# A change to a kernel

A Trainium2 kernel in raw Bass. Each change is traced through the code before it is run; then its result is given, and at the end why.

## The inputs

From the reference program:

~~~python
kernel_name = 'mk_conv_preact_d2_conv_nchw512_r4_0d3fc5'
~~~

The reference program's inputs, by name, type and shape:

~~~text
x: float32 [16, 128, 16, 16]
L0_conv_g_norm: float32 [128]
L0_conv_q_w1: float32 [128, 128]
L0_conv_q_dw: float32 [128, 1, 3, 3]
L0_conv_k_w1: float32 [128, 128]
L0_conv_k_dw: float32 [128, 1, 3, 3]
L0_conv_v_w1: float32 [128, 128]
L0_conv_v_dw: float32 [128, 1, 3, 3]
L0_conv_out_w: float32 [128, 128]
L0_conv_g_out: float32 [128]
L1_conv_w_qkv: float32 [384, 128]
L1_conv_w_dw: float32 [384, 1, 5, 5]
L1_conv_w_pw: float32 [384, 8, 1, 1]
L1_conv_w_proj: float32 [128, 256]
L1_conv_bn_gamma: float32 [128]
L1_conv_bn_beta: float32 [128]
L1_conv_bn_mean: float32 [128]
L1_conv_bn_var: float32 [128]
~~~

## The kernel

This version passes the check below. Parts that the changes do not touch are left out, as marked.

~~~python
from contextlib import ExitStack
import concourse.bass as bass
from concourse import mybir
F32 = mybir.dt.float32
F32R = mybir.dt.float32r
I32 = mybir.dt.int32
ALU = mybir.AluOpType
ACT = mybir.ActivationFunctionType
AX = mybir.AxisListType
P = 128
C = 128
B, HH, WW = 16, 16, 16
NPOS = HH * WW
PAIRS = B // 2
PC = 2 * NPOS
XL, XH = 4, 4
CG = 8
NG = 3 * C // CG
GT = C // CG
NQ = 4
QC = C // NQ
NS = NG // 2
TS = GT // 2
HC = C // 2
UC = NS * CG
# ... lines 26 to 29 left out
QN = B * HH // XQ
# ... lines 31 to 41 left out
QPAIRS = TS // 2
SINGLE_SETS = 2
# ... lines 44 to 52 left out
def conv_blocks_kernel(nc, x, g_norm, q_w1, q_dw, k_w1, k_dw, v_w1, v_dw, out_w, g_out,
                       w_qkv, w_dw, w_pw, w_proj, bn_gamma, bn_beta, bn_mean, bn_var, out):
    ctx = ExitStack()
    with ctx:
        def sb(name, shape, dt=F32):
            return ctx.enter_context(nc.sbuf_tensor(name, shape, dt))
        def sem(name):
            return ctx.enter_context(nc.semaphore(name))
        xin = sb("xin", [P, B * NPOS])
        half0 = xin[:, :].rearrange("p (i n) -> p i n", i=PAIRS)
        xres = sb("xres", [P, PAIRS, PC])
        cpos0 = sb("cpos0", [P, PAIRS * XL * C])
        tband = sb("tband", [P, TSLOTS, K1 * 3 * QC])
        taps = sb("taps", [P, NS * K1 * PITCH])
        ring_v = sb("ring_v", [P, 2, 2, XL * NQ, QC + 1])
        ctxm = sb("ctxm", [P, 2, 2, C + NH1])
        n0, n1 = (2 * PAD + NG * ks * PITCH for ks in (K0, K1))
        zrow0 = cpos0[0:CG, 0:n0]
        zrow1 = xres[0:CG].rearrange("p i n -> p (i n)")[:, 0:n1]
        dwst1 = cpos0[0:CG, n0:n0 + NG * K1 * K1]
# ... lines 73 to 78 stand in the diff
        w1t = sb("w1t", [P, 3 * C])
        wpt = sb("wpt", [P, 2, C])
        w1q = sb("w1q", [P, C])
        pw = sb("pw", [P, NS, CG])
        ident = sb("ident", [P, P])
        mean4 = sb("mean4", [P, P])
        mask16 = sb("mask16", [P, P])
        mask8 = sb("mask8", [P, P])
        mask_c = sb("mask_c", [P, CG])
        row_edge = sb("row_edge", [P, 2])
        mask_b = sb("mask_b", [P, 2])
# ... lines 90 to 111 left out
        rings = sb("rings", [P, 5, 2, PC])
        ring_a, ring_b, ring_c, ring_d, ring_e = (rings[:, n] for n in range(5))
        staging = rings[:, 3:5].rearrange("p r s n -> p (r s n)")
        wst = [staging[:, n * C:(n + 1) * C] for n in range(10)]
        wproj = staging[:, 7 * C:9 * C]
        pwrep = staging[:, 10 * C:13 * C].rearrange("p (t x c) -> p t x c", t=3, x=WW)
        pwst = staging[:, 13 * C:13 * C + 3 * CG].rearrange("p (t c) -> p t c", t=3)
        with nc.sbuf_tensor("cin", [P, NC, XH, XQ, CHUNK, QN], F32) as cin:
            pass
        cpos1 = sb("cpos1", [P, PAIRS * XL * C])
        cpos2 = sb("cpos2", [P, PAIRS * XL * C])
        half1 = sb("half1", [P, 2, PC])
        rest = sb("rest_of_cin", [P, NS * XH * B * HH - 2 * PAIRS * XL * C - 2 * PC])
        cpos = [t[:, :].rearrange("p (i x c) -> p i x c", i=PAIRS, x=XL) for t in (cpos0, cpos1, cpos2)]
        banks = ctx.enter_context(nc.psum_tensor("bank", [P, 8, 512], F32))
        bank = [banks[:, n, :] for n in range(8)]
# ... lines 128 to 163 left out
        s_tb = sem("band_ready")
        s_da = sem("odd_quads_of_first_quarters")
        s_dc = sem("other_chunks_odd_quads_of_third_quarter")
        s_oddp = sem("last_odd_quads_copied_by_gpsimd")
        s_odd = sem("last_odd_quads_copied_by_engines")
        s_db = [sem(f"last_odd_quads_of_chunk{n}") for n in range(NC)]
        s_grp = sem("conv_sets_done")
        s_ce = sem("conv_banks_free")
        s_qm = sem("a_q_max_ready")
        s_qs = sem("a_q_shifted")
        s_qe = sem("a_q_exp")
# ... lines 175 to 180 stand in the diff
        s_kt = sem("a_k_back_transposed")
        s_kp = sem("a_k_pos_major")
        s_vm = sem("a_v_masked")
        s_cx = sem("a_ctx_done")
        s_cm = sem("a_ctx_masked")
        s_o = sem("a_attn_done")
        s_th = sem("a_tanh_ready")
        s_sl = sem("a_silu_ready")
        s_pr = sem("a_proj_done")
        s_zt = sem("a_z_transposed")
        s_x1 = sem("x1_ready")
# ... lines 192 to 203 left out
        s_qc1 = sem("b_q_channel_major")
        s_num = sem("b_attn_done")
        s_div = sem("b_attn_divided")
        s_ot = sem("b_attn_transposed")
        s_half = sem("b_attn_channel_major")
        s_xb = sem("c_residual_biased")
        s_fin = sem("b_proj_done")
        s_y = sem("y_natural")
        s_out = [sem(f"out_stored_{n}") for n in ("even", "odd")]
        block = ctx.enter_context(nc.Block())
        def xg_slot(i):
# ... lines 215 to 220 stand in the diff
        def tile(t, xl):
            return t[:, xl * P:(xl + 1) * P]
        def image(t, b):
            return t.rearrange("p (n y b) -> p n y b", b=2, y=HH)[:, :, :, b]
        def image3(t, b):
            return t.rearrange("p (l h y b) -> p l h y b", l=XL, h=XH, b=2)[:, :, :, :, b]
        def natural(t):
            return t.rearrange("p (y h l) -> p l h y", h=XH, l=XL)
        def over_quarters(t):
            return t.unsqueeze(1).broadcast_to([P, NQ, QC])
        def by_quarter(t):
            return t.rearrange("p (h e) -> p h e", h=NQ)
        def quad(n):
            return slice(QC * n, QC * (n + 1))
        def heads_q(n):
            return cpos[0][:, :, :, quad(n)].rearrange("p i x (h d) -> p (i x) h d", d=HD0)
        def over_heads(t, n):
            return t[:, n].unsqueeze(3).broadcast_to([P, PAIRS * XL, 2, HD0])
        def half(n):
            return slice(HC * n, HC * (n + 1))
# ... lines 241 to 243 left out
        def unit(n):
            return banks[:, 2 * n:2 * n + 2, :].rearrange("p b n -> p (b n)").rearrange("p (l z) -> p l z", l=XL)
        def set_banks(n):
            if n >= 2 * NS - SINGLE_SETS:
                return 2 * ((NS // 2 + n - (2 * NS - SINGLE_SETS) - SINGLE_SETS // 2) % 4)
            return 2 * (n % 4 if n < NS else n // 2 % 4)
        def paired(n):
            return NS <= n < 2 * NS - SINGLE_SETS
        def blocks(t):
            return t.rearrange("p (x c) -> p x c", c=QC)
        def odd_quads(queue, g, r, to, q, done, c0=0, c1=NC):
            frm = to - 1 if r == 0 else (to + 1) % XH
            queue.dma_start(cin[quad(2 * g + r), c0:c1, to, q],
                            cin[quad(2 * g + 1 - r), c0:c1, frm, q]).then_inc(done, 16)
# ... lines 258 to 260 left out
        def copied_odd_quads(i, to, g, r):
            frm = to - 1 if r == 0 else (to + 1) % XH
# ... lines 263 to 265 left out
        def _(sp):
            for n in range(4):
                sp.dma_start(xin[:, n * 1024:(n + 1) * 1024].rearrange("p (b n) -> p b n", b=4),
                             x[4 * n:4 * n + 4].rearrange("b c h w -> c b (h w)")).then_inc(s_x[n], 16)
            sp.dma_start(staging[:, 4 * C:7 * C].rearrange("p (t c) -> p t c", t=3),
                          w_qkv.rearrange("(t p) c -> p t c", t=3)).then_inc(s_w, 16)
            sp.dma_start(wproj, w_proj).then_inc(s_w, 16)
            sp.dma_start(pwst, w_pw.rearrange("(t p) c h w -> p t (c h w)", t=3)).then_inc(s_w, 16)
            for n, vec in enumerate((g_out, bn_gamma, bn_beta, bn_mean, bn_var)):
                sp.dma_start(vecs[:, n + 1:n + 2], vec.rearrange("(c a) -> c a", a=1)).then_inc(s_w, 16)
            sp.wait_ge(s_z0, 1)
            sp.dma_start(rows0, zrow0).then_inc(s_r0, 16)
            sp.wait_ge(s_z1, 1)
            sp.dma_start(rows1, zrow1).then_inc(s_r1, 16)
            def spread(rows, ks, done):
                size = NS * ks * PITCH
                for g in range(2):
                    for r in range(2):
                        for l in range(XL):
                            o = PAD + g * size + ks // 2 - 2 - l + 4 * (1 - r)
                            at = QC * (2 * g + r) + CG * l
                            sp.dma_start(taps[at:at + CG, 0:size], rows[:, o:o + size]).then_inc(done, 16)
            def odd_quads_of_block(b):
                for q in range(XQ - 1):
                    sp.wait_ge(s_cin, 2 * PAIRS * b + 4 * (q + 1))
                    for done, c0, c1 in ((s_da, 0, 1), (s_dc, 1, NC)) if q == XQ - 2 else ((s_da, 0, NC),):
                        for to in (1, 3):
                            for g, r in GR:
                                odd_quads(sp, g, r, to, q, done, c0, c1)
                sp.wait_ge(s_cin, 2 * PAIRS * (b + 1))
                for r in range(2 * b):
                    both_odd_quads(sp, 0, r, 0)
                for c in range(1, NC):
                    for g, r in GR:
                        both_odd_quads(sp, g, r, c)
# ... lines 301 to 306 stand in the diff
            odd_quads_of_block(1)
            for m in range(QPAIRS):
                sp.wait_ge(s_qev, m + 1)
                rows = q_rows[m].rearrange("(z h g o) n -> h g z o n", h=2, g=2, o=CG)
                for h in range(2):
                    for g in range(2):
                        sp.dma_start(rows[h, g], q_staging(m)[half(h), g]).then_inc(s_qrow, 16)
                sp.wait_ge(s_qrow, 16 * 4 * (m + 1))
                to = q_channels[quad(m)].rearrange("p l h n -> p l (h n)")
                for r, h0, h1 in ((1, 1, 3), (0, 0, 1), (0, 3, 4)):
                    f = B * HH * (h0 == 3)
                    frm = q_rows[m, P * r:P * (r + 1)].rearrange("(l c) n -> c l n", c=QC)[:, :, f:f + (h1 - h0) * B * HH]
                    sp.dma_start(to[:, :, h0 * B * HH:h1 * B * HH], frm).then_inc(s_qch, 16)
            for i in range(PAIRS):
                for b in range(2):
                    sp.wait_ge(s_y, 2 * i + b + 1)
                    sp.dma_start(out[2 * i + b].rearrange("c h w -> c (h w)"),
                                 ring_b[:, i % 2, b * NPOS:(b + 1) * NPOS]).then_inc(s_out[i % 2], 16)
            for n in range(2):
                sp.wait_ge(s_out[n], 16 * PAIRS)
        @block.gpsimd
        def _(pool):
# ... lines 329 to 352 left out
            def tap_rows():
# ... lines 354 to 359 left out
                rows = zrow1[:, PAD:PAD + NG * K1 * PITCH].rearrange("c (g t s k n) -> c g t s k n", g=2, t=3, s=TS,
                                                                    k=K1)
                src = dwst1.rearrange("c (s g t k n) -> c g t s k n", s=TS, g=2, t=3, k=K1)
# ... lines 363 to 400 left out
            def band(n, ks, weight):
                if n >= TSLOTS:
                    pool.wait_ge(s_grp, n - TSLOTS + 1)
                src = taps[:, 0:NS * ks * PITCH].rearrange("p (s k n) -> p s k n", s=NS, k=ks)[:, n % NS]
                dst = tband[:, n % TSLOTS, 0:ks * 3 * QC].rearrange("p (k v z) -> p k v z", k=ks, v=3)[:, :, 0]
                g.tensor_tensor(out=dst.rearrange("p k (x o) -> p k x o", o=CG),
                                in0=src[:, :, 0:XL].unsqueeze(3).broadcast_to([P, ks, XL, CG]),
                                in1=weight.unsqueeze(1).unsqueeze(1).broadcast_to([P, ks, XL, CG]),
# ... lines 409 to 431 left out
            pool.wait_ge(s_t0, 16 * WW)
# ... lines 433 to 439 left out
                if m >= 0 and m % 2 == 0 and m // 2 < NQ:
                    q_shift(m // 2)
                m = n - 16
                if m >= 0 and m % 2 == 0 and m // 2 < NQ:
                    q_scale(m // 2)
            def mask_v(i, ready, values=None):
                values = blocks(cpos[2][:, i].rearrange("p x c -> p (x c)")) if values is None else blocks(values)
                for b in range(2):
                    last = g.tensor_scalar(ring_v[:, i % 2, b, :, 0:QC], values, mask_b[:, b:b + 1], 1.0,
                                           ALU.mult, ALU.mult)
                last.then_inc(ready, 1)
# ... lines 451 to 457 stand in the diff
                        pool.wait_ge(s_cx, step - 1)
                    mask_v(step, s_vm)
                if step == PAIRS + 1:
                    gn_of_lot(0)
                if step == PAIRS + 3:
                    gn_of_lot(1)
                if 0 <= step - 4 < PAIRS:
                    layernorm(PAIRS + step - 4)
            for i in range(PAIRS):
                if i == 3:
                    gn_of_lot(2)
                pool.wait_ge(s_vr, 2 * (i + 1))
                pool.wait_ge(s_cx, PAIRS) if i < 2 else pool.wait_ge(s_kv, i - 1)
                mask_v(i, s_v1, ring_b[:, i % 2, :])
                if i == 2:
                    pool.wait_ge(s_t1, 16 * WW)
                    pool.wait_ge(s_wte, 2)
                if 0 <= i - 2 < TSLOTS:
# ... lines 476 to 482 stand in the diff
        @block.scalar
        def _(act):
            a = nc.scalar
            for n, w in enumerate((q_w1, k_w1, v_w1, out_w)):
                act.dma_start(wst[n], w).then_inc(s_w0, 16)
            act.dma_start(vecs[:, 0:1], g_norm.rearrange("(c a) -> c a", a=1)).then_inc(s_w0, 16)
            for t, w in enumerate((q_dw, k_dw, v_dw)):
                n = GT * K0 * K0
                act.dma_start(dwst0[:, t * n:(t + 1) * n].rearrange("c (g k) -> c g k", g=GT),
                              w.rearrange("(g c) a h w -> c g (a h w)", c=CG)).then_inc(s_dw, 16)
            act.dma_start(dwst1.rearrange("c (g k) -> c g k", g=NG),
                          w_dw.rearrange("(g c) a h w -> c g (a h w)", c=CG)).then_inc(s_dw, 16)
            act.wait_ge(s_ident, 1)
            a.activation(kneg[:, 0:1], ident[:, 0:1], ACT.Exp)
# ... lines 497 to 500 left out
            def normed(n, src, dst):
                act.wait_ge(s_ln, n + 1)
                for xl in range(XL):
                    last = a.activation(tile(dst, xl), tile(src, xl), ACT.Identity,
                                        scale=ln_s[:, n % 2, xl:xl + 1], bias=ln_b[:, n % 2, xl:xl + 1])
                last.then_inc(s_nrm, 1)
            def xg(i):
                if i >= 2:
                    act.wait_ge(s_xgt, i - 1)
                for b in range(2 if i else 1):
                    n = 2 * i + b
                    last = a.activation(image3(ring_a[:, i % 2, :], b), natural(xin[:, n * NPOS:(n + 1) * NPOS]),
# ... lines 513 to 518 left out
            def xn(i):
# ... lines 520 to 522 left out
                a.copy(ring_c[:, i % 2, :], bank[2][:, :]).then_inc(s_xn, 1)
# ... lines 524 to 547 left out
            for h, r in GR:
                to_quad, from_quad = copied_odd_quads(PAIRS - 2, 1, h, r)
                a.copy(to_quad, from_quad).then_inc(s_odd, 1)
# ... lines 551 to 553 left out
            for r in range(2):
                to_quad, from_quad = copied_odd_quads(PAIRS - 1, 3, 0, r)
                a.copy(to_quad, from_quad).then_inc(s_odd, 1)
            act.wait_ge(s_wt, 2)
            a.copy(w1t[:, :].rearrange("p (t h e) -> p h t e", t=3, e=HD1),
                   bank[4][:, 0:3 * C].rearrange("p (h t e) -> p h t e", t=3, e=HD1))
            a.copy(w1q[:, :].rearrange("p (g s e) -> p g s e", g=2, e=HD1),
                   bank[4][:, 0:3 * C].rearrange("p (s g t e) -> p g s t e", g=2, t=3, e=HD1)[:, :, :, 0])
            for g in range(2):
                last = a.copy(pw[half(g), :, :].rearrange("p (t s) o -> p t s o", t=3),
                                  bank[5][half(g), 0:3 * C].rearrange("p (s g t o) -> p g t s o", s=TS, g=2, t=3)[:, g])
            last.then_inc(s_wte, 1)
            def residual(i):
                for b in range(2):
# ... lines 568 to 579 stand in the diff
                    a.activation(heads_q(m // 2), heads_q(m // 2), ACT.Exp).then_inc(s_qe, 1)
            def k_exp(i):
                act.wait_ge(s_kn, i + 1)
                if i >= 2:
# ... lines 584 to 590 stand in the diff
                act.wait_ge(s_kq, i + 1)
                if i >= 3:
                    act.wait_ge(s_o, i - 2)
                a.copy(q_slot(i), bank[1][:, :]).then_inc(s_qc, 1)
            def k_out(i):
                act.wait_ge(s_kt, i + 1)
                if i >= 2:
                    act.wait_ge(s_cx, i - 1)
                a.copy(ring_c[:, i % 2, :], bank[2][:, :]).then_inc(s_kp, 1)
            def tanh(i):
                act.wait_ge(s_o, i + 1)
# ... lines 602 to 610 left out
            def xg1(i):
# ... lines 612 to 614 left out
                elif i >= 3:
                    act.wait_ge(s_qkv, 2 * (PAIRS + i - 2))
                    act.wait_ge(s_qp, i - 2)
                for b in range(2):
                    n = 2 * i + b
                    last = a.activation(image(xg_slot(i), b), image(xres[:, i, :], b),
                                        ACT.Identity, scale=gn_s[:, n:n + 1], bias=gn_b[:, n:n + 1])
                last.then_inc(s_xg1, 1)
            def front1(i):
                act.wait_ge(s_cx, PAIRS) if i < 2 else act.wait_ge(s_kv, i - 1)
                act.wait_ge(s_o, PAIRS) if i < 2 else act.wait_ge(s_v1, i - 1)
                for n in range(2):
                    act.wait_ge(s_cin, 2 * (PAIRS + i) + n + 1)
                    at = slice(n * PC // 2, (n + 1) * PC // 2)
# ... lines 629 to 631 left out
                    a.copy(ring_b[:, i % 2, at].rearrange("p (l c) -> p l c", l=XL),
                           ps[:, :, 2 * HC:3 * HC]).then_inc(s_vr, 1)
            def raw_q_out(i):
                act.wait_ge(s_qp, i + 1)
                act.wait_ge(s_pr, PAIRS) if i < 2 else act.wait_ge(s_num, i - 1)
                a.activation(ring_d[:, i % 2, :].rearrange("p (b n y) -> p b n y", b=2, y=HH),
                             bank[4][:, :].rearrange("p (n y b) -> p b n y", b=2, y=HH), ACT.Relu).then_inc(s_q1, 1)
            def second_q_out(m):
                act.wait_ge(s_grp, NS + 2 * m + 2)
                if m >= 2:
                    act.wait_ge(s_qrow, 16 * 4 * (m - 1))
                n = set_banks(NS + 2 * m)
                a.copy(q_staging(m), banks[:, n:n + 2, :]).then_inc(s_qev, 1)
            def q_out1(n):
                if n == 0:
                    act.wait_ge(s_qch, 16 * 3 * QPAIRS)
                act.wait_ge(s_num, PAIRS + n - 1)
                frm = q_channels[:, :, :, n * 2 * HH:(n + 1) * 2 * HH].rearrange("p l h (y b) -> p b (l h) y", b=2)
                for b in range(2):
                    last = a.activation(ring_d[:, n % 2, b * NPOS:(b + 1) * NPOS].rearrange("p (x y) -> p x y", y=HH),
                                        frm[:, b], ACT.Relu)
                last.then_inc(s_qc1, 1)
            def half_out(i):
                act.wait_ge(s_ot, i + 1)
# ... lines 656 to 662 stand in the diff
                if 0 <= step - 3 < PAIRS:
# ... lines 664 to 669 stand in the diff
                if n == -2:
                    xg1(0)
                    xg1(1)
                if n >= 1 and n + 2 < PAIRS:
                    xg1(n + 2)
                if 0 <= n + 1 < PAIRS:
                    front1(n + 1)
                if n == 0:
                    xg1(2)
                if 0 <= n < PAIRS:
                    raw_q_out(n)
                if n == PAIRS - 2:
                    last_odd_quads_of_block1()
                if 0 <= n - 4 < TSLOTS:
                    edges(NS + n - 4, K1)
                if n == PAIRS + 1:
                    second_q_out(0)
                    for k in range(2):
# ... lines 688 to 694 stand in the diff
                if n >= TSLOTS + 2:
                    edges(NS + n, K1)
                if n in (TSLOTS + 1, TSLOTS + 3, TSLOTS + 5):
                    second_q_out((n - TSLOTS + 1) // 2)
                if n >= 2 * TS + TSLOTS:
                    k_relu(n - 2 * TS - TSLOTS)
            for i in range(PAIRS - TSLOTS, PAIRS):
                k_relu(i)
            act.wait_ge(s_fold, 2)
            for i in range(PAIRS):
                last = a.activation(xres[:, i, :], xres[:, i, :], ACT.Identity, bias=bn_bias[:, :])
            last.then_inc(s_xb, 1)
            def half1_out(i):
# ... lines 708 to 710 left out
                a.copy(half1[:, i % 2, :], bank[7][:, :]).then_inc(s_half, 1)
            act.wait_ge(s_grp, 2 * NS)
# ... lines 713 to 718 left out
        def _(dve):
# ... lines 720 to 725 left out
            def small_masks():
                v.tensor_reduce(mask_c[:, :], ident[:, :].rearrange("p (j o) -> p o j", o=CG), op=ALU.add, axis=AX.X)
                link(v.tensor_reduce(mask_b[:, :], ident[:, :].rearrange("p (h y b) -> p b h y", h=XH, b=2),
# ... lines 729 to 737 left out
            def spread_pointwise():
                dve.wait_ge(s_w, 16 * 8)
                for t in range(3):
                    last = v.tensor_copy(pwrep[:, t], pwst[:, t, :].unsqueeze(1).broadcast_to([P, WW, CG]))
# ... lines 742 to 758 left out
            def moments(n, src):
                dve.wait_ge(s_xgt, n + 1) if n < PAIRS else dve.wait_ge(s_pr, n - PAIRS + 1)
                for xl in range(XL):
                    last = v.bn_stats(lstats[:, xl, :], tile(src, xl))
# ... lines 763 to 765 left out
                for xl in range(XL):
                    last = v.bn_aggr(lmv[:, n % 2, xl, :], lstats[:, xl, :])
                last.then_inc(s_lmv, 1)
                dve.wait_ge(s_lmv, n + 1)
            def conv_in(n, i, ps):
                o = i % 2 * QN // 2
                v.transpose(cin[:, :, 2 * n, i // 2, :, o:o + QN // 2],
                            ps[:, :, 0:UC].rearrange("p l (s c) -> p s l c", c=CG)).then_inc(s_cin, 1)
# ... lines 774 to 787 left out
            v.tensor_scalar(image3(ring_a[:, 0, :], 1), natural(xin[:, NPOS:2 * NPOS]), gn_s[:, 1:2], gn_b[:, 1:2],
# ... lines 789 to 809 left out
            def conv_out(n):
                dve.wait_ge(s_grp, n + 1)
                for q in range(2):
                    g = 2 * (n % TS) + q
                    to, frm = cpos[n % NS // TS], bank[set_banks(n) + q]
                    if paired(n):
                        for x in range(2):
                            last = v.transpose(to[half(x), :, :, g * CG:(g + 1) * CG],
                                               frm[half(n % 2), x * B * HH:(x + 1) * B * HH])
                    else:
                        last = v.transpose(to[:, :, :, g * CG:(g + 1) * CG], frm[:, 0:B * HH])
                last.then_inc(s_ce, 1)
            def q_max(n):
                dve.wait_ge(s_ce, 2 * n + 2)
                v.tensor_reduce(qmax[:, n], heads_q(n), op=ALU.max, axis=AX.X).then_inc(s_qm, 1)
            def q_sum(n):
                dve.wait_ge(s_qe, n + 1)
# ... lines 827 to 845 stand in the diff
                dve.wait_ge(s_cx, i + 1)
                if i >= 2:
                    dve.wait_ge(s_o, i - 1)
                for b in range(2):
                    last = v.scalar_tensor_tensor(
                        out=by_quarter(ctxm[:, i % 2, b, 0:C]), in0=over_quarters(bank[3][:, b * QC:(b + 1) * QC]),
                        scalar=krec[:, 2 * i + b:2 * i + b + 1], in1=by_quarter(mask16[:, :]),
                        op0=ALU.mult, op1=ALU.mult)
                last.then_inc(s_cm, 1)
            def silu(i):
                dve.wait_ge(s_th, i + 1)
# ... lines 857 to 863 left out
            def x1_stats(i):
                dve.wait_ge(s_x1, i + 1)
                for b in range(2):
                    last = v.bn_stats(gstats[:, 2 * i + b, :], image(xres[:, i, :], b))
# ... lines 868 to 881 left out
            def attn_div(n):
# ... lines 883 to 886 left out
                sums = banks[:, 5:7, 0:2 * (C + NH1)].rearrange("p b (j c) -> p b j c", j=2)[:, :, :, C:C + NH1]
# ... lines 888 to 902 left out
            for step in range(FRONT1 + PAIRS + 1):
# ... lines 904 to 907 left out
                    gn_read_of_lot(1)
                if 0 <= step - 4 < PAIRS:
                    moments(PAIRS + step - 4, bank[5 + step % 2][:, :])
                if step == GN1[0][2] + 1:
                    gn_read_of_lot(0)
                if 0 <= step - 6 < PAIRS:
                    x1_stats(step - 6)
                if 0 <= step - 2 < PAIRS:
                    ctx_mask(step - 2)
                if 0 <= step - 3 < PAIRS:
                    silu(step - 3)
# ... lines 919 to 931 stand in the diff
                        conv_in(p, n + 1, unit(p))
                        if p == 0 and n + 1 == 0:
                            gn_variance_of_lot(1)
                if step == GN1[2][2]:
                    gn_variance_of_lot(2)
                if step == GN1[2][2] + 1:
                    gn_read_of_lot(2)
                if 0 <= n - 1 < PAIRS:
                    kv_mask(n - 1)
# ... lines 941 to 947 stand in the diff
                                       mask_b[:, b:b + 1], None, ALU.mult)
            last.then_inc(s_vfirst, 1)
            def y(i):
                dve.wait_ge(s_fin, i + 1)
                if i >= 2:
                    dve.wait_ge(s_out[i % 2], 32 * (i // 2))
                for b in range(2):
                    v.tensor_tensor(natural(ring_b[:, i % 2, b * NPOS:(b + 1) * NPOS]),
                                    bank[2][:, b * NPOS:(b + 1) * NPOS].rearrange("p (l h y) -> p l h y", l=XL, h=XH),
                                    image3(xres[:, i, :], b), ALU.add).then_inc(s_y, 1)
            dve.wait_ge(s_xb, 1)
# ... lines 959 to 966 left out
        def _(pe):
            t_ = nc.tensor
            def transposes(dst, src):
                for xl in range(XL):
                    last = t_.transpose(tile(dst, xl), src(xl), ident[:, :])
                return last
# ... lines 973 to 981 left out
            def units(n, rows, w, n0):
                for l in range(XL):
                    for g in range(2):
                        for r in range(2):
                            x = (XL * (2 * n + r) - 2 + l) % WW
                            at = x % XL * P + x // XL * QC
                            o = l % 2 * US
                            last = product(bank[n0 + 2 * n + l // 2][quad(2 * g + r), o:o + UC], rows[:, at:at + QC],
                                           w[:, :].rearrange("p (s g c) -> p g s c", g=2, c=CG)[:, g])
# ... lines 991 to 1000 left out
            def back(i):
# ... lines 1002 to 1004 left out
                transposes(bank[2], lambda xl: tile(ring_b[:, i % 2, :], xl)).then_inc(s_nrm_t, 1)
# ... lines 1006 to 1013 left out
            for step in range(PAIRS + 3):
                if step < PAIRS:
# ... lines 1016 to 1021 left out
                    transposes(bank[X_BANKS[i % 3]], lambda xl: tile(ring_a[:, i % 2, :], xl)).then_inc(s_xgt, 1)
# ... lines 1023 to 1032 left out
            pe.wait_ge(s_nrm, PAIRS)
            pe.wait_ge(s_bnw, 1)
            pe.wait_ge(s_w, 16 * 8)
            pe.wait_ge(s_cin, 2 * PAIRS)
            for n in range(3):
                t_.transpose(tile(bank[4], n), wst[4 + n], ident[:, :])
            for n in range(3):
                last = product(tile(bank[5], n), pwrep[:, n].rearrange("p x c -> p (x c)"), ident[:, :])
            last.then_inc(s_wt, 1)
            def conv(n, ks):
                s, band = n % NS, tband[:, n % TSLOTS, :]
# ... lines 1044 to 1052 stand in the diff
                    pe.wait_ge(s_oddp, 4 + 2)
                if n == CHUNK:
                    pe.wait_ge(s_dc, 16 * 8)
                if n in (CHUNK, 2 * CHUNK):
                    pe.wait_ge(s_db[n // CHUNK], 16 * 4)
                for k in order:
                    dy = k - ks // 2
                    lo, hi = max(0, -dy), min(HH, HH - dy)
                    for j in (0, 2, 1, 3):
                        o = (3 * k + VARIANT[j]) * QC
                        for g in range(2):
                            at = quad(j if n < NS else ROW_QUAD[j])
                            dst = bank[set_banks(n) + g][at, 0:B * HH].rearrange("p (q i n) -> p q i n", q=XQ, i=2)
                            src = cin[half(g), s // CHUNK, j, :, s % CHUNK].rearrange("p q (i n) -> p q i n", i=2)
                            last = product(dst[:, :, :, 2 * lo:2 * hi], band[half(g), o:o + QC],
                                           src[:, :, :, 2 * (lo + dy):2 * (hi + dy)],
                                           start=k == order[0], stop=k == order[-1])
                last.then_inc(s_grp, 1)
            def conv_two_sets(m):
                order = [K1 // 2] + [k for k in range(K1) if k != K1 // 2]
                pe.wait_ge(s_tb, NS + 2 * m + 2)
# ... lines 1074 to 1080 stand in the diff
                if 2 * m == CHUNK:
                    pe.wait_ge(s_dc, 2 * 16 * 8)
                if 2 * m % CHUNK == 0:
                    pe.wait_ge(s_db[c], (2 if c else 1) * 16 * 4)
                for k in order:
                    dy = k - K1 // 2
                    lo, hi = max(0, -dy), min(HH, HH - dy)
                    for variant, x0, x1 in ((0, 1, 3), (1, 0, 1), (2, 3, 4)):
                        at = (3 * k + variant) * QC
                        for h in range(2):
                            s = 2 * m + h
                            for g in range(2):
                                o = B * HH * (variant == 2)
                                dst = bank[set_banks(NS + 2 * m) + g][quad(2 * h + (variant == 0)), o:o + (x1 - x0) * B * HH]
                                src = cin[half(g), c, x0:x1, :, s % CHUNK].rearrange("p x q (i n) -> p (x q) i n", i=2)
                                last = product(dst.rearrange("p (x i n) -> p x i n", i=2, n=QN // 2)[:, :, :, 2 * lo:2 * hi],
                                               tband[half(g), s % TSLOTS, at:at + QC],
                                               src[:, :, :, 2 * (lo + dy):2 * (hi + dy)],
# ... lines 1099 to 1122 stand in the diff
            def context(i):
                pe.wait_ge(s_kp, i + 1)
                pe.wait_ge(s_vm, i + 1)
                if i >= 1:
                    pe.wait_ge(s_cm, i)
                for xl in range(XL):
                    for h in range(NQ):
                        last = product(bank[3][quad(h), 0:2 * QC], tile(ring_c[:, i % 2, :], xl)[:, quad(h)],
                                       ring_v[:, i % 2, :, xl * NQ + h, 0:QC], start=xl == 0, stop=xl == XL - 1)
                last.then_inc(s_cx, 1)
            def attend(i):
# ... lines 1134 to 1137 left out
                for b in range(2):
                    last = product(image(bank[4][:, :], b), ctxm[:, i % 2, b, 0:C], image(q_slot(i), b))
                last.then_inc(s_o, 1)
            def project(i):
# ... lines 1142 to 1146 left out
                for xl in range(XL):
                    last = product(tile(bank[5 + i % 2], xl), tile(ring_d[:, i % 2, :], xl), owt[:, :])
                last.then_inc(s_pr, 1)
            def z_transpose(i):
# ... lines 1151 to 1153 left out
                transposes(bank[7], lambda xl: tile(ring_e[:, i % 2, :], xl)).then_inc(s_zt, 1)
            def qkv1(i):
                pe.wait_ge(s_xg1, i + 1)
                if i == 0:
                    pe.wait_ge(s_ke, PAIRS)
# ... lines 1159 to 1170 left out
            def kv_product(n):
                if n < PAIRS:
                    pe.wait_ge(s_vr, 2 * (n + 1))
                else:
                    pe.wait_ge(s_k1, n - PAIRS + 1)
                if n == PAIRS:
                    pe.wait_ge(s_vfirst, 1)
                else:
                    pe.wait_ge(s_v1, n + 1 if n < PAIRS else n)
                if n == 0:
                    pe.wait_ge(s_nrm, 2 * PAIRS)
                else:
                    pe.wait_ge(s_kvm, n)
# ... lines 1184 to 1190 stand in the diff
                            rows, cols = half(q // 2), slice(x * HC + q % 2 * QC, x * HC + q % 2 * QC + QC)
                            k, values = ring_c[rows, n % 2, cols], ring_v[rows, n % 2, :, 2 * x + q % 2, :]
                        else:
                            k, values = cpos[1][:, n - PAIRS, x, quad(q)], ring_v[:, n % 2, :, x * NQ + q, :]
                        to = kv_sums(n).rearrange("p b c -> p (b c)")[quad(q)]
                        last = product(to, k, values, start=x == 0,
                                       stop=x == (2 * XL if n < PAIRS else XL) - 1)
                last.then_inc(s_kv, 1)
            def attend1(n):
                pe.wait_ge(s_kvm, n + 1)
                pe.wait_ge(s_q1, n + 1) if n < PAIRS else pe.wait_ge(s_qc1, n - PAIRS + 1)
# ... lines 1202 to 1210 left out
            def o_transpose(n):
# ... lines 1212 to 1216 left out
                transposes(bank[7], lambda xl: tile(ring_e[:, n % 2, :], xl)).then_inc(s_ot, 1)
            def gn_of_block1(c, k):
                i0, i1, _ = GN1[c]
                if k == 0:
                    pe.wait_ge((s_ke, s_sl, s_x1)[c], PAIRS)
                gn_mean(2 + c, k, 2 * i0, 2 * (i1 - i0), gn_sums[c])
            for step in range(FRONT1 + PAIRS + 2):
                n = step - FRONT1
                if 0 <= step - 6 < PAIRS:
                    z_transpose(step - 6)
                if step == GN1[1][2] + 1:
                    gn_of_block1(1, 1)
                if 0 <= step - 4 < PAIRS:
                    project(step - 4)
                if step == GN1[0][2] + 1:
                    gn_of_block1(0, 1)
                if 0 <= step - 3 < PAIRS:
                    attend(step - 3)
# ... lines 1235 to 1243 stand in the diff
                        last = t_.transpose(tile(bank[6], k), wst[9 - k], ident[:, :])
                    last.then_inc(s_wt, 1)
                if step == GN1[0][2]:
                    gn_of_block1(0, 0)
                if 0 <= n + 1 < PAIRS:
                    qkv1(n + 1)
                if step == GN1[2][2] + 1:
                    gn_of_block1(2, 1)
                if 0 <= n - 1 < PAIRS and n < PAIRS - 1:
                    kv_product(n - 1)
                if 0 <= n < PAIRS:
# ... lines 1255 to 1269 left out
                    attend1(n - 1)
            o_transpose(PAIRS - 1)
            pe.wait_ge(s_div, PAIRS)
            pe.wait_ge(s_q1, PAIRS)
            for m in range(SETS_AHEAD, (NS - SINGLE_SETS) // 2):
                if m == 3:
                    pe.wait_ge(s_half, PAIRS)
                conv_two_sets(m)
            for n in range(2 * NS - SINGLE_SETS, 2 * NS):
                conv(n, K1)
            def final(i, half):
# ... lines 1281 to 1287 stand in the diff
                               start=half == 0, stop=half == 1)
                if half == 1:
                    last.then_inc(s_fin, 1)
            for step in range(PAIRS + 3):
                if 0 <= step - 3 < PAIRS:
                    if step > 3:
                        final(step - 3, 0)
                    final(step - 3, 1)
                if 0 <= step - 2 < PAIRS:
                    o_transpose(PAIRS + step - 2)
                if step == 0:
# ... lines 1299 to 1306 left out
def kernel(**inputs):
# ... lines 1308 to 1313 left out
    for name in _INS:
        a = _np.ascontiguousarray(inputs[name])
        arrays[f"in_{name}_dram"] = a
        args.append(nc.dram_tensor(f"in_{name}_dram", a.shape, _mybir.dt.from_np(a.dtype), kind="ExternalInput").ap())
    shape = inputs["x"].shape
    args.append(nc.dram_tensor("out_dram", shape, _mybir.dt.float32, kind="ExternalOutput").ap())
# ... lines 1320 to 1322 left out
~~~

## The check

Each version is built for the chip and then run in the instruction-level simulator with its race detector on. The run must end, and the outputs must be finite and agree with the reference within bounds. A version can fail by a data race, a semaphore race, a deadlock, NaN or inf, wrong values, a read of memory that it has not written, or a refusal by the build. The simulator fills memory that was never written with NaN and refuses most reads of bytes that still belong to an earlier tile.

## Change 1, to the kernel above

~~~diff
--- before.py
+++ after.py
@@ -73,6 +73,7 @@
         dwst0 = cpos0[0:CG, n0 + NG * K1 * K1:n0 + NG * (K1 * K1 + K0 * K0)]
         rows0 = nc.dram_tensor("tap_rows0", (CG, n0), F32).ap()
         rows1 = nc.dram_tensor("tap_rows1", (CG, n1), F32).ap()
+        k_rows = nc.dram_tensor("k_rows", (WW, P, B * HH), F32).ap()
         q_rows = nc.dram_tensor("q_rows", (QPAIRS, 2 * P, 2 * B * HH), F32).ap()
         w0t = sb("w0t", [P, 3 * C])
         owt = sb("owt", [P, C])
@@ -175,6 +176,9 @@
         s_qr = sem("a_q_reciprocal_ready")
         s_qn = sem("a_q_normed")
         s_kq = sem("a_kq_transposed")
+        s_kev = sem("a_k_sets_out_of_psum")
+        s_krow = [sem(f"a_k_sets_of_group{n}_in_dram") for n in range(TS // 2)]
+        s_kch = sem("a_k_channel_major")
         s_kn = sem("a_k_max_ready")
         s_ke = sem("a_k_exp_ready")
         s_qc = sem("a_q_channel_major")
@@ -215,6 +219,12 @@
             return half0[:, PAIRS - 1, :] if i % 3 == 2 else ring_a[:, i % 3, :]
         def q_slot(i):
             return rest[:, 0:PC] if i % 3 == 2 else ring_b[:, i % 3, :]
+        k_channels = cpos1[:, :].rearrange("p (x n) -> p x n", x=WW)
+        def k_staging(m):
+            return rings[:, m % 6 // 2, m % 2].rearrange("p (g n) -> p g n", g=2)
+        def k_image(i, b):
+            of_pair = k_channels[:, :, i * 2 * HH:(i + 1) * 2 * HH]
+            return of_pair.rearrange("p (h l) (y b) -> p l h y b", h=XH, b=2)[:, :, :, :, b]
         q_channels = cpos0[:, :].rearrange("p (l h n) -> p l h n", l=XL, h=XH)
         def q_staging(m):
             return rings[:, 2 * (m % 2)].rearrange("p s (f n) -> p s (f n)", f=2)
@@ -301,6 +311,18 @@
             sp.wait_ge(s_r0, 16)
             spread(rows0, K0, s_t0)
             odd_quads_of_block(0)
+            def k_back_in(m):
+                sp.wait_ge(s_krow[m // 2], 16 * 4)
+                c = slice(2 * CG * m, 2 * CG * (m + 2))
+                sp.dma_start(k_channels[c], k_rows[:, c].rearrange("x c n -> c x n")).then_inc(s_kch, 16)
+            for m in range(TS):
+                sp.wait_ge(s_kev, m + 1)
+                for g in range(2):
+                    c0 = CG * (2 * m + g)
+                    sp.dma_start(k_rows[:, c0:c0 + CG], k_staging(m)[:, g]).then_inc(s_krow[m // 2], 16)
+                if m in (3, 5, 7):
+                    k_back_in(m - 3)
+            k_back_in(TS - 2)
             sp.wait_ge(s_r1, 16)
             sp.wait_ge(s_tn, NS)
             spread(rows1, K1, s_t1)
@@ -451,7 +473,7 @@
             def gn_of_lot(c):
                 i0, i1, _ = GN1[c]
                 gn_scale(2 + c, 2 * i0, 2 * (i1 - i0))
-            pool.wait_ge(s_ce, NS)
+            pool.wait_ge(s_ce, NS - TS)
             for step in range(PAIRS + 4):
                 if step < PAIRS:
                     if step >= 2:
@@ -476,7 +498,7 @@
                     band1(i - 2)
             for n in range(TSLOTS, NS):
                 band1(n)
-            pool.wait_ge(s_ce, 2 * NS - TS)
+            pool.wait_ge(s_ce, 2 * NS - 2 * TS)
             for i in range(1, PAIRS):
                 pool.wait_ge(s_kv, PAIRS + i - 1)
                 mask_v(i, s_v1)
@@ -568,12 +590,20 @@
                     last = a.copy(image3(xres[:, i, :], b),
                                   natural(xin[:, (2 * i + b) * NPOS:(2 * i + b + 1) * NPOS]))
                 last.then_inc(s_xp, 1)
+            def k_set_out(m):
+                act.wait_ge(s_grp, TS + m + 1)
+                if m >= 6:
+                    act.wait_ge(s_krow[m // 2 - 3], 16 * 4)
+                n = set_banks(TS + m)
+                a.copy(k_staging(m), banks[:, n:n + 2, 0:B * HH]).then_inc(s_kev, 1)
             act.wait_ge(s_r1, 16)
             for n in range(NS):
                 if n >= TSLOTS:
                     edges(n, K0)
                 if 4 <= n < 4 + PAIRS:
                     residual(n - 4)
+                if TS + 3 <= n < 2 * TS + 3:
+                    k_set_out(n - TS - 3)
                 m = n - 9
                 if m >= 0 and m % 2 == 0 and m // 2 < NQ:
                     act.wait_ge(s_qs, m // 2 + 1)
@@ -584,7 +614,7 @@
                     act.wait_ge(s_kt, i - 1)
                 for b in range(2):
                     n = 2 * i + b
-                    last = a.activation(image(ring_a[:, i % 2, :], b), image(bank[0][:, :], b), ACT.Exp,
+                    last = a.activation(image3(ring_a[:, i % 2, :], b), k_image(i, b), ACT.Exp,
                                         bias=kneg[:, n:n + 1], accum_out=ksum[:, n:n + 1])
                 last.then_inc(s_ke, 1)
             def q_out(i):
@@ -656,7 +686,6 @@
                 a.copy(half0[:, i, :], bank[7][:, :]).then_inc(s_half, 1)
             for step in range(FRONT1 + PAIRS + 4):
                 if 0 <= step - 1 < PAIRS:
-                    q_out(step - 1)
                     k_exp(step - 1)
                 if 0 <= step - 5 < PAIRS:
                     z_normed(step - 5)
@@ -664,6 +693,7 @@
                     tanh(step - 3)
                 if 0 <= step - 1 < PAIRS:
                     k_out(step - 1)
+                    q_out(step - 1)
                 n = step - FRONT1
                 if 0 <= n - 4 < PAIRS:
                     half_out(n - 4)
@@ -688,7 +718,7 @@
                         edges(NS + TSLOTS + k, K1)
             def k_relu(i):
                 if i == 0:
-                    act.wait_ge(s_ce, NS + TS)
+                    act.wait_ge(s_ce, NS)
                 k = cpos[1][:, i].rearrange("p x c -> p (x c)")
                 a.activation(k, k, ACT.Relu).then_inc(s_k1, 1)
             for n in range(TSLOTS, NS):
@@ -827,19 +857,22 @@
                 link(v.tensor_reduce(qsum[:, n], heads_q(n), op=ALU.add, axis=AX.X))
                 v.reciprocal(qsum[:, n], qsum[:, n]).then_inc(s_qr, 1)
             def k_max(i):
-                dve.wait_ge(s_kq, i + 1)
+                if i == 0:
+                    dve.wait_ge(s_kch, 16 * TS // 2)
                 v.tensor_reduce(kneg[:, 2 * i:2 * i + 2],
-                                bank[0][:, :].rearrange("p (n y b) -> p b n y", b=2, y=HH),
+                                k_channels[:, :, i * 2 * HH:(i + 1) * 2 * HH].rearrange("p x (y b) -> p b x y", b=2),
                                 op=ALU.max, axis=AX.XY, negate=True).then_inc(s_kn, 1)
             dve.wait_ge(s_r0, 16)
             for n in range(NS):
-                conv_out(n)
+                if n // TS != 1:
+                    conv_out(n)
+                if n >= NS - 2:
+                    k_max(n - (NS - 2))
                 if n % 2 == 1 and n // 2 < NQ:
                     q_max(n // 2)
                 m = n - 9
                 if m >= 0 and m % 2 == 0 and m // 2 < NQ:
                     q_sum(m // 2)
-            k_max(0)
             def ctx_mask(i):
                 dve.wait_ge(s_ke, i + 1)
                 link(v.reciprocal(krec[:, 2 * i:2 * i + 2], ksum[:, 2 * i:2 * i + 2]))
@@ -919,13 +952,14 @@
                 if step == 2:
                     dve.wait_ge(s_wt, 3)
                     v.tensor_copy(wpt[:, :, :].rearrange("p t c -> p (t c)"), bank[6][:, 0:2 * C]).then_inc(s_wte, 1)
-                if 1 <= step < PAIRS:
-                    k_max(step)
+                if 1 <= step < PAIRS // 2:
+                    k_max(2 * step)
+                    k_max(2 * step + 1)
                 if step == GN1[0][2]:
                     gn_variance_of_lot(0)
                 if 0 <= n + 1 < PAIRS:
                     if n + 1 == 0:
-                        dve.wait_ge(s_kq, PAIRS)
+                        dve.wait_ge(s_ke, PAIRS)
                         dve.wait_ge(s_vm, PAIRS)
                     for p in range(2):
                         dve.wait_ge(s_qkv, 2 * (PAIRS + n + 1) + p + 1)
@@ -941,7 +975,7 @@
                     attn_div(n - 1)
             for n in range(NS + TS, 2 * NS):
                 conv_out(n)
-            dve.wait_ge(s_ce, 2 * NS - TS)
+            dve.wait_ge(s_ce, 2 * NS - 2 * TS)
             dve.wait_ge(s_kv, PAIRS - 1)
             for b in range(2):
                 last = v.tensor_scalar(ring_v[:, 0, b, :, 0:QC], blocks(cpos[2][:, 0].rearrange("p x c -> p (x c)")),
@@ -1044,9 +1078,11 @@
                 order = [ks // 2] + [k for k in range(ks) if k != ks // 2]
                 pe.wait_ge(s_tb, n + 1)
                 if n >= NS:
-                    pe.wait_ge(s_ce, 2 * NS - TS - 8 + 2 * (n - (2 * NS - SINGLE_SETS)))
+                    pe.wait_ge(s_ce, 2 * NS - 2 * TS - 8 + 2 * (n - (2 * NS - SINGLE_SETS)))
+                elif TS <= s - 4 < 2 * TS:
+                    pe.wait_ge(s_kev, s - 4 - TS + 1)
                 elif s >= 4:
-                    pe.wait_ge(s_ce, n - 3)
+                    pe.wait_ge(s_ce, s - 3 - (TS if s - 4 >= 2 * TS else 0))
                 if n == 0:
                     pe.wait_ge(s_da, (XQ - 1) * 16 * 8)
                     pe.wait_ge(s_odd, 4 + 2 + 4)
@@ -1074,7 +1110,7 @@
                 if 4 <= m < 4 + QPAIRS:
                     pe.wait_ge(s_qev, m - 3)
                 elif m >= 4:
-                    pe.wait_ge(s_ce, NS + 2 * (m - 3) - TS)
+                    pe.wait_ge(s_ce, NS + 2 * (m - 3) - 2 * TS)
                 if m == 0:
                     pe.wait_ge(s_da, 2 * (XQ - 1) * 16 * 8)
                 c = 2 * m // CHUNK
@@ -1099,24 +1135,21 @@
                                                start=k == order[0] and variant != 2, stop=k == order[-1])
                             if k == order[-1] and variant == 2:
                                 last.then_inc(s_grp, 1)
-            def kq_transpose(i):
+            def q_transpose(i):
                 if i == 0:
-                    pe.wait_ge(s_ce, NS - 3)
+                    pe.wait_ge(s_ce, NS - 3 - TS)
                     pe.wait_ge(s_qn, NQ)
                 else:
-                    pe.wait_ge(s_ke, i)
                     pe.wait_ge(s_qc, i)
-                transposes(bank[0], lambda xl: cpos[1][:, i, xl])
                 transposes(bank[1], lambda xl: cpos[0][:, i, xl]).then_inc(s_kq, 1)
             for n in range(NS):
                 if n == 2:
                     pe.wait_ge(s_wte, 2)
                 conv(n, K0)
-            kq_transpose(0)
             def k_back(i):
                 pe.wait_ge(s_ke, i + 1)
                 if i == 0:
-                    pe.wait_ge(s_ce, NS)
+                    pe.wait_ge(s_ce, NS - TS)
                 if i >= 1:
                     pe.wait_ge(s_kp, i)
                 transposes(bank[2], lambda xl: tile(ring_a[:, i % 2, :], xl)).then_inc(s_kt, 1)
@@ -1184,7 +1217,7 @@
                 if 1 <= n < PAIRS:
                     pe.wait_ge(s_div, n)
                 if n == PAIRS:
-                    pe.wait_ge(s_ce, 2 * NS - TS)
+                    pe.wait_ge(s_ce, 2 * NS - 2 * TS)
                 for x in range(2 * XL if n < PAIRS else XL):
                     for q in range(NQ):
                         if n < PAIRS:
@@ -1235,9 +1268,8 @@
                 if 0 <= step - 2 < PAIRS:
                     context(step - 2)
                 if 0 <= step - 1 < PAIRS:
+                    q_transpose(step - 1)
                     k_back(step - 1)
-                if 1 <= step < PAIRS:
-                    kq_transpose(step)
                 if step == 1:
                     pe.wait_ge(s_fold, 1)
                     for k in range(2):
@@ -1281,7 +1313,7 @@
                 if half == 1:
                     pe.wait_ge(s_half, PAIRS + i + 1)
                 elif i == 0:
-                    pe.wait_ge(s_ce, 2 * NS - TS - 4)
+                    pe.wait_ge(s_ce, 2 * NS - 2 * TS - 4)
                 else:
                     pe.wait_ge(s_y, 2 * i)
                 last = product(bank[2][:, :], wpt[:, half, :], half1[:, i % 2, :] if half else half0[:, i, :],
~~~

### Trace

1. Hunks in order.
   - DRAM `k_rows` (16, 128, 256); semaphores `s_kev`, `s_krow[4]`, `s_kch`.
   - Views: `k_channels` over `cpos1`, `k_staging` over rings 0 to 2, and `k_image`.
   - SP stores k sets and loads them back before spreading `rows1`.
   - Pool, ACT, DVE and PE waits on `s_ce` drop by TS.
   - ACT gains `k_set_out`; `k_exp` reads `k_image`; `q_out` moves behind `k_out`.
   - DVE skips `conv_out(8..15)`; `k_max` reads `k_channels`; the cin guard changes from `s_kq` to `s_ke`.
   - PE `conv` takes `s_kev` for the k banks; `kq_transpose` becomes `q_transpose`, without bank 0.

2. Constants: NG = 48, NS = 24, GT = 16, TS = 8, PAIRS = 8, PC = 512, QPAIRS = 4. `k_staging(m)` is `[128, 2, 256]`: m = 0,1 go to ring_a, 2,3 to ring_b, 4,5 to ring_c, and 6,7 to ring_a again. `banks[:, n:n+2, 0:B*HH]` is `[128, 2, 256]`, so the ACT copy matches, in fp32 from PSUM, legal for ScalarE.

3. Is the data layout right? `conv` puts quad j on partitions 32j onward, with l and c inside it (x = 4j + l, 8 channels). The store of 128 partitions into `k_rows[:, c0:c0+8]` therefore counts x·8 + c, with c0 = 8(2m+g). The old `conv_out` used channel `g*CG` with g = 2(n%8)+q, the same number. The 2-D against 3-D DMA form matches the `q_rows[h, g]` stores. A load takes 32 channels: `k_back_in(0)` gives 0..31, and 2, 4, 6 give the rest up to 127.

4. Column order: the conv column is pair·32 + y·2 + b. `k_image` splits x as (h l) and yields l, h, y. `image3` on ring_a is (l h y b), so the column is l·128 + h·32 + 2y + b. The old transpose of `cpos[1][:, i, xl]` placed position p = 32h + 2y + b in tile l. These are identical. `k_max` reduces x and y and keeps b, giving the two columns of `kneg`. Values close.

5. DMA counts: each `s_krow[k]` gets two sets × two DMAs × 16 = 64, and each wait is for 64, the full total. `s_kch` gets 4 × 16 = 64; the wait is `16 * TS // 2` = 64. The Trainium skill's DMA page says only a full count proves that the data landed; no partial wait is made on either. Slot reuse: m = 6 and m = 7 wait `s_krow[0]`, which covers m = 0,1, the former owners of those slots.

6. Does the DMA into `cpos1` hit live cin? `cpos1` overlays the first 4096 floats of cin, inside the first chunk. The first load follows `s_kev` 4, hence conv(11) complete. The old `conv_out(8)` wrote that memory after only `s_grp` 9, and PE program order puts all reads by sets 0 to 7 before that. Later DMAs are ordered through `s_grp`, `s_kev` and `s_krow`. Closed.

7. PSUM reuse in `conv`. s = 8..11 waits `s_ce` 5..8. s = 12 waits `s_kev` 1 (set 8, same banks), s = 19 waits `s_kev` 8. s = 20 waits `s_ce` 20-3-8 = 9: eight q sets plus conv_out(16), the last user of banks 0 and 1. s = 23 waits 12, conv_out(19). Exact.

8. Other totals: block A now gives 16. `q_transpose(0)` waits 13 = 8 + sets 16..20, and set 20 holds bank 1. `k_back(0)` waits 16. Block 1 k sets bring 24, as `k_relu` asks. `conv_two_sets(8)` waits 24+10-16 = 18, sets 32 and 33. The final total is 32 = 2·24-16. `final` waits 28, and the single sets wait 24 and 26; each moved by exactly eight.

9. Deadlock around ACT? `k_set_out(0)` runs at ACT n = 11, after `edges(11)`, and needs conv(8). conv(12) needs `s_kev` 1 and edges(12), both following it. At n = 17, m = 6 needs `s_krow[0]`, stored by SP from sets 0,1. SP at m = 3 waits `s_krow[1]` only after its own stores of it; for m = 3 the call is `k_back_in(0)`, group 0, so this is looser still. DVE blocks on `s_kch` at n = 22, after conv_out(22); that needs only ACT n = 18 and conv(15). No loop. `rows1` spreading is later, but `s_t1` is wanted only by Pool in block 1.

10. Steps loop: PE step i+1 runs `q_transpose(i)` (needs `s_qc` i, from ACT step i) and then `k_back(i)` (needs `s_ke` i+1, first in ACT step i+1). ACT then does `k_out(i)` and `q_out(i)`. DVE supplies `k_max` 0,1 early and then 2,3 / 4,5 / 6,7 in steps 1 to 3. No cycle appears.

11. Does q_out(0) overwrite ring_b under the staging stores? It now follows `k_exp(0)`, which waits `s_kn` 1, which follows `s_kch` 64; SP saw every `s_krow` at 64 before issuing those loads. ring_a and ring_c writes are behind the same chain. The first staging copies follow conv(8), after all block A front transposes on PE. Closed.

12. The reorder weakens `s_ke`: formerly k_exp(7) followed q_out(7), so `s_ke` 8 implied bank 1 was read. `qkv1(0)` waits `s_ke` 8 but also `s_xg1` 1. xg1(0) needs lot 0 scales, whose PE work waits `s_ke` 8, so xg1(0) cannot sit before ACT step 8, and there it stands behind q_out(7) on a FIFO engine. Closed for `qkv1`. `gn_of_block1(0, 0)` also uses `s_ke` 8; its `gn_sums[0]` bank is in left-out lines. Bank 0 would be safe; bank 1 would not be covered by that wait. The printed lines do not show a conflict.

13. cin guard: before block 1 conv_in, DVE waits `s_ke` 8, so every `k_image` read is over, and every `k_max` read too, since `k_exp` waits `s_kn`. `qkv1(0)` already awaited `s_ke` 8, so no new cycle. `q_transpose` reads only `cpos0`, outside cin.

14. Forecast: layouts, counts and orders agree. The riskiest new access is the load into `k_channels` and the reuse of rings 0 to 2, closed by `s_krow` at 64 and `s_kch` at 64. The remaining doubt is the hidden bank of step 12. A pass is expected.

Verdict before the run: it passes the check (chance of passing: 82 in 100).

### Result

The version passed the check. It also gave the right result on a Trainium2 chip.

## Why change 1 passed

A near version failed with a semaphore race:

~~~text
SemaphoreRace: SP (I-142) waits for semaphore $155 a_k_sets_in_dram >= 64, which can be met by SP (I-130) (incremented it to 16), SP (I-131) (incremented it to 32), SP (I-133) (incremented it to 48), SP (I-134) (incremented it to 64) and also by SP (I-136) (incremented it to 80), SP (I-137) (incremented it to 96), SP (I-139) (incremented it to 112), SP (I-140) (incremented it to 128): on hardware the wait may pass after either.
~~~

From that version to this one:

~~~diff
--- before.py
+++ after.py
@@ -178,5 +178,5 @@
         s_kq = sem("a_kq_transposed")
         s_kev = sem("a_k_sets_out_of_psum")
-        s_krow = sem("a_k_sets_in_dram")
+        s_krow = [sem(f"a_k_sets_of_group{n}_in_dram") for n in range(TS // 2)]
         s_kch = sem("a_k_channel_major")
         s_kn = sem("a_k_max_ready")
@@ -313,5 +313,5 @@
             odd_quads_of_block(0)
             def k_back_in(m):
-                sp.wait_ge(s_krow, 16 * 2 * (m + 2))
+                sp.wait_ge(s_krow[m // 2], 16 * 4)
                 c = slice(2 * CG * m, 2 * CG * (m + 2))
                 sp.dma_start(k_channels[c], k_rows[:, c].rearrange("x c n -> c x n")).then_inc(s_kch, 16)
@@ -320,5 +320,5 @@
                 for g in range(2):
                     c0 = CG * (2 * m + g)
-                    sp.dma_start(k_rows[:, c0:c0 + CG], k_staging(m)[:, g]).then_inc(s_krow, 16)
+                    sp.dma_start(k_rows[:, c0:c0 + CG], k_staging(m)[:, g]).then_inc(s_krow[m // 2], 16)
                 if m in (3, 5, 7):
                     k_back_in(m - 3)
@@ -594,5 +594,5 @@
                 act.wait_ge(s_grp, TS + m + 1)
                 if m >= 6:
-                    act.wait_ge(s_krow, 16 * 2 * (m - 5))
+                    act.wait_ge(s_krow[m // 2 - 3], 16 * 4)
                 n = set_banks(TS + m)
                 a.copy(k_staging(m), banks[:, n:n + 2, 0:B * HH]).then_inc(s_kev, 1)
~~~

The most fragile place is `k_back_in`. It loads 32 channels of `k_rows` while stores of later k sets are already issued. On SP, `k_back_in(0)` is called at m = 3, after the stores of sets 0 to 3, eight DMAs in all, but it needs only sets 0 and 1.

The near version counted all stores on one `s_krow`, and its first wait was for `16 * 2 * (m + 2)` = 64. The message lists I-130, I-131, I-133 and I-134 reaching 64, and also I-136, I-137, I-139 and I-140 reaching 128. These are likely sets 0, 1 and sets 2, 3. Completions of later stores could fill the count, so the load could read rows of `k_rows` not yet written. The message states this rule. The Trainium skill's DMA page gives the mechanism: two DMAs in flight that share a semaphore can let a wait pass early, and completion is not in issue order.

Here `s_krow[m // 2]` receives only its group's four DMAs, 4 × 16 = 64, and both waits ask for that full total: `sp.wait_ge(s_krow[m // 2], 16 * 4)`, and ACT's `s_krow[m // 2 - 3]` before sets 6 and 7 reuse the slots of sets 0 and 1. `s_kch` is shared by four loads, but its only wait is for all 64.

The trace in hindsight. The forecast was right. Step 5 decided it: 64 per group, each wait for the full total, and sets 6 and 7 behind `s_krow[0]`. It did not spell out that one shared count would have raced.

Step 9 is false at "SP at m = 3 waits `s_krow[1]`": `k_back_in(m - 3)` is `k_back_in(0)`, which waits `s_krow[0]`, as the same step then says.

Step 12 rested on left-out lines: the bank of `gn_sums[0]`, `FRONT1` and `GN1`. Step 6 also used `CHUNK`, whose definition is left out. The passing simulator run found no conflict at either place; the right result on the chip agrees for that run, without proving the unseen order.

To carry over. When a change stages data through DRAM with several DMAs in flight, check for each wait that every increment to that semaphore is part of the count waited for, or is ordered after the wait or after the increments that the wait counts. Where an increment is none of these, give each group its own semaphore.
